# A change to a kernel

A Trainium2 kernel in raw Bass. Each change is traced through the code before it is run; then its result is given, and at the end why.

## The inputs

The reference program's inputs, by name, type and shape:

~~~text
x: float32 [32, 128, 128]
ctx_1024: float32 [32, 77, 128]
mask_1x1xSxS2_fk1: float32 [1, 1, 128, 77]
L0_attn_w_qkv: float32 [128, 3072]
L0_attn_w_gates: float32 [128, 16]
L0_attn_w_out: float32 [1024, 128]
L0_xattn_wq: float32 [128, 128]
L0_xattn_bq: float32 [128]
L0_xattn_wk: float32 [128, 128]
L0_xattn_bk: float32 [128]
L0_xattn_wv: float32 [128, 128]
L0_xattn_bv: float32 [128]
L0_xattn_wo: float32 [128, 128]
L0_xattn_bo: float32 [128]
L0_ffn_Wr: float32 [128, 8]
L0_ffn_W1: float32 [8, 128, 512]
L0_ffn_b1: float32 [8, 512]
L0_ffn_W2: float32 [8, 512, 128]
L0_ffn_b2: float32 [8, 128]
~~~

## The kernel

This version passes the check below. Parts that the changes do not touch are left out, as marked.

~~~python
from contextlib import ExitStack
import concourse.bass as bass
from concourse import mybir
ALU = mybir.AluOpType
ACT = mybir.ActivationFunctionType
AX = mybir.AxisListType
F32 = mybir.dt.float32
BF16 = mybir.dt.bfloat16
I32 = mybir.dt.int32
P = 128
B = 32
H, DH = 16, 64
INNER = H * DH
NCH = INNER // P
SOFTCAP = 50.0
S2 = 77
XD = P // H
NE, FF = 8, 512
NFC = FF // P
REGION = B * P + P
# ... lines 21 to 24 left out
EPS = 1e-5
HEAD_W = DH + 1
def head_of(wave, k):
    return 8 * (wave // 2) + 2 * k + wave % 2
class Chain:
    def __init__(self, eng, sem, per):
        self.eng, self.sem, self.per = eng, sem, per
    def start(self, batch):
        self.base, self.k = batch * self.per, 0
    def mark(self, ins):
        self.k += 1
        ins.then_inc(self.sem, 1)
    def need(self):
        self.eng.wait_ge(self.sem, self.base + self.k)
    def link(self, ins):
        self.mark(ins)
        self.need()
    def end(self):
        assert self.k == self.per, (self.k, self.per)
def at_least(eng, sem, value):
    if not isinstance(value, int) or value > 0:
        eng.wait_ge(sem, value)
def has(n, low, high):
    return not isinstance(n, int) or low <= n <= high
def run_steps(eng, step, early=lambda: None):
# ... lines 50 to 55 left out
    with eng.Fori(2, B // 2 - 1) as i:
        step(i, 0)
        step(i, 1)
    for i in (B // 2 - 1, B // 2):
        step(i, 0)
        step(i, 1)
def decoder_layer(nc, x, xT, ctxT, mask, w_qkv, w_gates, w_out, wq, bq, wk, bk, wv, bv, wo, bo,
# ... lines 63 to 65 left out
    with ExitStack() as ctx:
        def sb(name, shape, dt=F32):
            return ctx.enter_context(nc.sbuf_tensor(name, shape, dt))
        def sem(name):
            return ctx.enter_context(nc.semaphore(name))
        ps = ctx.enter_context(nc.psum_tensor("ps", [P, 8, 512], F32))
        wqkv_sb = sb("wqkv_sb", [P, 3 * INNER])
        wg_sb = sb("wg_sb", [P, H])
        wout_sb = sb("wout_sb", [P, NCH, P])
        wq_sb, wk_sb, wv_sb, wo_sb = (sb(f"{w}_sb", [P, P]) for w in ("wq", "wk", "wv", "wo"))
        bq_sb, bk_sb = sb("bq_sb", [P, 1]), sb("bk_sb", [P, 1])
        bv_sb, bo_sb = sb("bv_sb", [S2, P]), sb("bo_sb", [P, P])
# ... lines 78 to 80 left out
        mask_sb = sb("mask_sb", [P, S2])
        ident = sb("ident", [P, P])
        before = sb("before", [P, P])
        ones = sb("ones", [P, P])
        head_rows = sb("head_rows", [P, H])
        in_group = sb("in_group", [P, 4])
        before_b = sb("before_b", [P, P], BF16)
        ones_b = sb("ones_b", [P, P], BF16)
        falling = sb("falling", [P, NE])
        region_of = sb("region_of", [P, NE])
        half_neg = sb("half_neg", [P, 2])
        xT_sb = [sb(f"xT_sb{u}", [P, P]) for u in range(2)]
        x_sb = [sb(f"x_sb{u}", [P, P]) for u in range(2)]
        ctx_sb = [sb(f"ctx_sb{u}", [P, S2]) for u in range(2)]
        qT = [sb(f"qT{u}", [P, NCH, P]) for u in range(2)]
        kT = [sb(f"kT{u}", [P, NCH, P]) for u in range(2)]
        v1 = [sb(f"v1{u}", [P, H, HEAD_W]) for u in range(2)]
        probs = [sb(f"probs{g}", [P, 4, P]) for g in range(4)]
        gate_z, gate_e, gate_1, gate = (sb(f"gate_{s}", [P, H]) for s in ("z", "e", "1", "g"))
# ... lines 100 to 104 left out
        y2 = sb("y2", [P, P])
        bn = sb("bn", [P, 2, 6])
        mv = sb("mv", [P, 2, 2])
        var_eps = sb("var_eps", [P, 2])
        rstd = sb("rstd", [P, 2])
        x1 = [sb(f"x1_{u}", [P, P]) for u in range(2)]
        x1_bo = sb("x1_bo", [P, P])
        x1T = sb("x1T", [P, P])
        q1T = sb("q1T", [P, P])
        k_exp = sb("k_exp", [P, 4, S2])
        v_exp = sb("v_exp", [S2, H, 32])
        logits = sb("logits", [P, H, S2])
        lowest = sb("lowest", [P, H])
        xsum = sb("xsum", [P, H])
        xrec = sb("xrec", [P, H])
        xprobsT = sb("xprobsT", [S2, H, P])
        xattnT = sb("xattnT", [P, P])
# ... lines 122 to 128 left out
        r_first = sb("r_first", [P, 1])
        one_hot = sb("one_hot", [P, NE])
        one_hot_b = sb("one_hot_b", [P, NE], BF16)
# ... lines 132 to 159 left out
        bn3 = sb("bn3", [P, 6])
        mv3 = [sb(f"mv3_{k}", [P, 2]) for k in range(2)]
        var3 = sb("var3", [P, 1])
        rstd3 = [sb(f"rstd3_{k}", [P, 1]) for k in range(2)]
        x3 = [sb(f"x3_{k}", [P, P]) for k in range(4)]
        tok_i = [sb(f"tok_i{k}", [P, 1], I32) for k in range(4)]
        first_w, other_w, ffn_w, b_loaded = sem("first_w"), sem("other_w"), sem("ffn_w"), sem("b_loaded")
        xT_loaded = [sem(f"xT_loaded{u}") for u in range(2)]
        x_loaded = [sem(f"x_loaded{u}") for u in range(2)]
        ctx_loaded = [sem(f"ctx_loaded{u}") for u in range(2)]
        pool_const, dve_const = sem("pool_const"), sem("dve_const")
        proj_ready, qk_kept, v_kept = sem("proj_ready"), sem("qk_kept"), sem("v_kept")
        scores_ready, tanh_done, exp_done, causal_done = (
            sem("scores_ready"), sem("tanh_done"), sem("exp_done"), sem("causal_done"))
        av_ready, attn_kept = sem("av_ready"), sem("attn_kept")
# ... lines 175 to 186 stand in the diff
        y2_ready, y2_kept = sem("y2_ready"), sem("y2_kept")
        x2T_ready, x2T_kept = sem("x2T_ready"), sem("x2T_kept")
        router_ready, router_kept, r_exp_done = sem("router_ready"), sem("router_kept"), sem("r_exp_done")
        one_hot_done, place_ready, place_kept = sem("one_hot_done"), sem("place_ready"), sem("place_kept")
        row_done = sem("row_done")
        scattered = [sem(f"scattered{u}") for u in range(2)]
        dve_s, dve_x, dve_r, dve_t = sem("dve_s"), sem("dve_x"), sem("dve_r"), sem("dve_t")
        pool_ln = sem("pool_ln")
        pool_passed, dve_passed = sem("pool_passed"), sem("dve_passed")
        tail_done, tails_written, table_done = sem("tail_done"), sem("tails_written"), sem("table_done")
        b_split, b_placed = sem("b_split"), sem("b_placed")
        trow_loaded = [sem(f"trow_loaded{k}") for k in range(4)]
        xeT_ready, xeT_kept = sem("xeT_ready"), sem("xeT_kept")
        hid_ready, gelu_done = sem("hid_ready"), sem("gelu_done")
        hidT_ready, hidT_kept = sem("hidT_ready"), sem("hidT_kept")
        y3_ready, y3_kept = sem("y3_ready"), sem("y3_kept")
# ... lines 203 to 211 left out
        def _(sp):
            def load_batch(i, u):
                b = 2 * i + u
                if not (isinstance(b, int) and b < 2):
                    at_least(sp, gates_ready, b - 1)
                sp.dma_start(xT_sb[u][:], xT[:, bass.ds(b * P, P)]).then_inc(xT_loaded[u], 16)
                at_least(sp, qkv1_ready, b - 1)
                sp.dma_start(ctx_sb[u][:], ctxT[:, bass.ds(b * S2, S2)]).then_inc(ctx_loaded[u], 16)
# ... lines 220 to 223 left out
            sp.dma_start(xT_sb[0][:], xT[:, 0:P]).then_inc(xT_loaded[0], 16)
            sp.dma_start(wg_sb[:], w_gates).then_inc(first_w, 16)
            sp.dma_start(wout_sb[:], w_out.rearrange("(c p) d -> p c d", p=P)).then_inc(first_w, 16)
            sp.dma_start(xT_sb[1][:], xT[:, P:2 * P]).then_inc(xT_loaded[1], 16)
            for u in range(2):
                sp.dma_start(ctx_sb[u][:], ctxT[:, u * S2:(u + 1) * S2]).then_inc(ctx_loaded[u], 16)
                sp.dma_start(x_sb[u][:], x[u * P:(u + 1) * P, :]).then_inc(x_loaded[u], 16)
            for dst, src in ((wq_sb, wq), (wk_sb, wk), (wv_sb, wv), (wo_sb, wo), (bq_sb, bq), (bk_sb, bk),
                             (wr_sb, Wr), (mask_sb, mask)):
                sp.dma_start(dst[:], src).then_inc(other_w, 16)
            sp.dma_start(bv_sb[:], bv.partition_broadcast(S2)).then_inc(other_w, 16)
# ... lines 235 to 241 left out
            with sp.Fori(1, B // 2) as i:
# ... lines 243 to 250 left out
            sp.wait_ge(scattered[0], 16 * (B // 2))
            sp.wait_ge(scattered[1], 16 * (B // 2))
# ... lines 253 to 264 left out
        def _(pool):
# ... lines 266 to 277 left out
            const(pool.memset(half_neg[:], -0.5))
            const(pool.iota(falling[:], [[-1, NE]], base=NE, channel_multiplier=0,
# ... lines 280 to 291 left out
            const(select(ident[:], ident[:], [[-1, P]], ALU.is_equal, cm=1))
            const(select(before[:], before[:], [[1, P]], ALU.is_gt, cm=-1))
            const(select(head_rows[:], head_rows[:], [[-XD, H]], ALU.is_ge, cm=1))
            const(pool.memset(nobody_row[:, TOKEN:TOKEN + 1], NOBODY))
            for u in range(2):
                const(pool.iota(row[u][:, TOKEN:TOKEN + 1], [[0, 1]], base=(u - 2) * P, channel_multiplier=1,
                                allow_small_or_imprecise_dtypes=True))
            settle()
            const(select(head_rows[:], head_rows[:], [[XD, H]], ALU.is_ge, base=XD - 1, cm=-1))
            assert count[0] == N_POOL_CONST
            settle()
            pool.dma_start(scratch[NE * REGION:NE * REGION + P, :], nobody_row[:]).then_inc(tails_written, 16)
            def take_wait():
                pool.sem_inc(pool_passed, 1)
            def step(i, u):
                n = 2 * i + u
                m, r = n - 1, n - 2
                def causal(g):
# ... lines 310 to 315 stand in the diff
                    pool.tensor_tensor(x1_bo[:], x1[1 - u][:], bo_sb[:], ALU.add).then_inc(x1_bo_done, 1)
                if has(n, 0, B - 1):
                    causal(0)
                    causal(1)
# ... lines 320 to 345 stand in the diff
            for e in range(NE):
                pool.indirect_dma_start(scratch[0:NE * REGION, :], bass.IndirectOffsetOnAxis(tail_i[:, e:e + 1], 0),
                                        nobody_row[:], None).then_inc(tails_written, 16)
            def tile(jj, k):
                j = 4 * jj + k
                pool.wait_ge(stats3_done, j + 1)
                take_wait()
                pool.tensor_scalar(var3[:], mv3[k % 2][:, 1:2], EPS, None, ALU.add).then_inc(pool_3, 1)
                pool.wait_ge(pool_3, j + 1)
                take_wait()
                pool.tensor_tensor(rstd3[k % 2][:], var3[:], half_neg[:, 0:1], ALU.pow).then_inc(rstd3_done, 1)
                pool.wait_ge(x3_done, j + 1)
                take_wait()
                pool.indirect_dma_start(out_rows, bass.IndirectOffsetOnAxis(tok_i[k][:, 0:1], 0), x3[k][:], None,
                                        bounds_check=B * P - 1, oob_is_err=False).then_inc(out_written[k], 16)
# ... lines 361 to 364 left out
        def _(act):
            def step(i, u):
                n = 2 * i + u
                m, r = n - 1, n - 2
                def capped(g):
                    at_least(act, scores_ready, 4 * n + g + 1)
                    nc.scalar.activation(probs[g][:], ps[:, g % 2, :].rearrange("p (h i) -> p h i", h=4), ACT.Tanh,
                                         scale=1.0 / (DH ** 0.5 * SOFTCAP)).then_inc(tanh_done, 1)
                def exped(g):
                    act.wait_ge(tanh_done, 4 * n + g + 1)
                    nc.scalar.activation(probs[g][:], probs[g][:], ACT.Exp, scale=SOFTCAP).then_inc(exp_done, 1)
                if has(n, 0, B - 1):
                    capped(0)
                    capped(1)
                    exped(0)
                    exped(1)
                    at_least(act, gates_kept, n + 1)
                    nc.scalar.activation(gate_e[:], gate_z[:], ACT.Exp, scale=-1.0).then_inc(gate_exp_done, 1)
                if has(n, 0, B - 1):
                    capped(2)
                    capped(3)
                    exped(2)
                    exped(3)
                if has(n, 2, B + 1):
                    at_least(act, one_hot_done, r + 1)
# ... lines 390 to 400 stand in the diff
                        nc.scalar.copy(v1[1 - u][:, 8 * half:8 * half + 8, 0:DH],
                                       ps[:, 6 + half, :].rearrange("p (h d) -> p h d", d=DH)).then_inc(v_kept, 1)
                if has(n, 1, B):
                    for g in range(4):
                        at_least(act, xpT_ready, 4 * m + g + 1)
                        nc.scalar.copy(xprobsT[:, 4 * g:4 * g + 4, :],
                                       ps[0:S2, 2 + g, :].rearrange("p (h i) -> p h i", h=4)).then_inc(xpT_kept, 1)
            act.wait_ge(pool_const, N_POOL_CONST)
            run_steps(act, step)
            def gelu(j, k):
                act.wait_ge(hid_ready, j + 1)
                nc.scalar.activation(hid[k % 2][:], ps[:, 2 + k % 2, :], ACT.Gelu).then_inc(gelu_done, 1)
            def keep_hidT(j, k):
                act.wait_ge(hidT_ready, j + 1)
                nc.scalar.copy(hidT[k % 2][:], ps[:, 4 + k % 2, :].rearrange("p (c i) -> p c i", c=NFC)).then_inc(
                    hidT_kept, 1)
            gelu(0, 0)
            with act.Fori(0, NT // 4 - 1) as jj:
                for k in range(4):
                    keep_hidT(4 * jj + k, k)
                    gelu(4 * jj + k + 1, k + 1)
            for j in range(NT - 4, NT):
                keep_hidT(j, j)
                if j + 1 < NT:
# ... lines 425 to 431 stand in the diff
                m, r = n - 1, n - 2
                has_s, has_x, has_r, has_p = (has(n, 0, B - 1), has(n, 1, B), has(n, 2, B + 1), has(n, -1, B - 2))
                S.start(n)
                X.start(m)
                R.start(r)
                def keep_qk(j):
                    if has_p:
                        at_least(dve, proj_ready, 6 * (n + 1) + j + 1)
                        bank, dst = (2, 3, 6, 7)[j], (qT, kT)[j // 2][1 - u]
                        dve.tensor_copy(dst[:, 4 * (j % 2):4 * (j % 2) + 4, :],
                                        ps[:, bank, :].rearrange("p (c t) -> p c t", c=4)).then_inc(qk_kept, 1)
                av_out = ps[:, 0:2, 0:4 * HEAD_W].rearrange("p g (k d) -> p g k d", d=HEAD_W)
                def over_sums(half):
                    at_least(dve, av_ready, 2 * n + half + 1)
                    S.mark(dve.reciprocal(rsum[:], av_out[:, :, :, DH]))
                def with_gates(half):
                    g = gate[:, 8 * half:8 * half + 8].rearrange("p (k g) -> p g k", g=2)
                    S.need()
                    S.mark(dve.tensor_tensor(rgate[:], rsum[:], g, ALU.mult))
                def normalise(half):
                    dst = attn[:, 512 * half:512 * half + 512].rearrange("p (k g d) -> p g k d", g=2, d=DH)
                    S.need()
                    dve.tensor_tensor(dst, av_out[:, :, :, 0:DH],
                                      rgate[:].unsqueeze(3).broadcast_to([P, 2, 4, DH]),
                                      ALU.mult).then_inc(attn_kept, 1)
                def masked(g):
                    at_least(dve, xscores_ready, 4 * m + g + 1)
                    dve.scalar_tensor_tensor(logits[:, 4 * g:4 * g + 4, :],
                                             ps[:, 2 + g, 0:4 * S2].rearrange("p (h k) -> p h k", h=4),
                                             -(XD ** -0.5), mask_sb[:].unsqueeze(1).broadcast_to([P, 4, S2]),
                                             ALU.mult, ALU.add).then_inc(xscores_kept, 1)
# ... lines 463 to 473 stand in the diff
                if has_x:
                    dve.tensor_scalar(x1[1 - u][:], y1[:], mv[:, 0, 0:1], rstd[:, 0:1], ALU.subtract,
                                      ALU.mult).then_inc(x1_done, 1)
                if has_r:
                    at_least(dve, scattered[u], 16 * (i - 1))
                    dve.tensor_scalar(row[u][:, 0:P], y2[:], mv[:, 1, 0:1], rstd[:, 1:2], ALU.subtract,
                                      ALU.mult).then_inc(x2_done, 1)
                keep_qk(1)
                if has_x:
                    at_least(dve, x1T_ready, m + 1)
                    dve.tensor_copy(x1T[:], ps[:, 4, 0:P]).then_inc(x1T_kept, 1)
                if has_r:
                    at_least(dve, x2T_ready, r + 1)
                    dve.tensor_copy(x2T[:], ps[:, 5, 0:P]).then_inc(x2T_kept, 1)
                keep_qk(2)
                if has_r:
                    at_least(dve, router_ready, r + 1)
                    lg = ps[:, 5, 0:NE]
                    R.mark(dve.tensor_reduce(r_max[:], lg, AX.X, ALU.max))
                if has_s:
                    at_least(dve, gate_exp_done, n + 1)
                    S.mark(dve.tensor_scalar(gate_1[:], gate_e[:], 1.0, None, ALU.add))
                if has_r:
                    R.need()
                    R.mark(dve.tensor_scalar(r_low[:], lg, r_max[:, 0:1], None, ALU.subtract))
                    R.mark(dve.scalar_tensor_tensor(r_key[:], lg, r_max[:, 0:1], falling[:], ALU.is_equal, ALU.mult))
                if has_s:
                    S.need()
                    S.mark(dve.reciprocal(gate[:], gate_1[:]))
                if has_r:
                    R.need()
                    R.mark(dve.tensor_reduce(r_first[:], r_key[:], AX.X, ALU.max))
# ... lines 506 to 523 stand in the diff
                    at_least(dve, place_ready, r + 1)
                    R.mark(dve.tensor_tensor(r_at[:], ps[:, 5, P:P + NE], placed[:], ALU.add))
                if has_s:
                    with_gates(0)
                if has_r:
                    R.need()
                    dve.tensor_tensor(placed[:], ps[:, 5, P + NE:P + 2 * NE], placed[:], ALU.add).then_inc(place_kept, 1)
                if has_s:
                    normalise(0)
                if has_x:
                    masked(0)
                if has_r:
                    dve.wait_ge(one_hot_done, r + 1)
                    R.mark(dve.tensor_tensor(r_pos[:], r_at[:], one_hot[:], ALU.mult))
                if has_x:
# ... lines 539 to 541 left out
                if has_r:
                    R.need()
                    R.mark(dve.tensor_reduce(pos_f[:], r_pos[:], AX.X, ALU.add))
                if has_x:
                    masked(3)
                if has_r:
                    R.need()
                    R.mark(dve.tensor_copy(pos_i[u][:], pos_f[:]))
                if has_x:
                    minimum(1)
                keep_qk(3)
                if has_r:
                    R.mark(dve.tensor_scalar(row[u][:, TOKEN:TOKEN + 1], row[u][:, TOKEN:TOKEN + 1], 2.0 * P, None,
                                             ALU.add))
                    dve.wait_ge(r_exp_done, r + 1)
                    R.need()
                    dve.reciprocal(row[u][:, PROB:PROB + 1], r_sum[:]).then_inc(row_done, 1)
                if has_x:
                    over_xsums(0)
                if has_s:
                    over_sums(1)
                    with_gates(1)
# ... lines 564 to 569 stand in the diff
                        dve.tensor_copy(attnT[:, 4 * k:4 * k + 4, :],
                                        ps[:, k, :].rearrange("p (c i) -> p c i", c=4)).then_inc(attnT_kept, 1)
                if has_s:
                    at_least(dve, y_ready, n + 1)
                    dve.wait_ge(x_loaded[u], 16 * (i + 1))
                    dve.tensor_tensor(y1[:], ps[:, 2, 0:P], x_sb[u][:], ALU.add).then_inc(y_kept, 1)
# ... lines 576 to 598 stand in the diff
                dve.wait_ge(b_loaded, 32)
                for w in range(2):
                    T.link(dve.tensor_copy(b_part[w][0][:], b_in[w][:]))
                    T.link(dve.tensor_tensor(b_rest[w][:], b_in[w][:], b_part[w][0][:], ALU.subtract))
                    T.link(dve.tensor_copy(b_part[w][1][:], b_rest[w][:]))
                    T.link(dve.tensor_tensor(b_rest[w][:], b_rest[w][:], b_part[w][1][:], ALU.subtract))
                    T.link(dve.tensor_copy(b_part[w][2][:], b_rest[w][:]))
                dve.memset(ones_3[:], 1.0).then_inc(b_split, 1)
            v_diag = bass.AP(v_exp[:].tensor, v_exp[:].offset, [list(v_exp[:].ap[0]), [P, 4], [32 + XD, 4], [1, XD]])
            dve.wait_ge(pool_const, N_POOL_CONST)
            dve.tensor_reduce(in_group[:], head_rows[:, :].rearrange("p (g k) -> p k g", g=4), AX.X,
                              ALU.add).then_inc(dve_const, 1)
            dve.wait_ge(other_w, 16 * N_OTHER)
            dve.tensor_scalar(mask_sb[:], mask_sb[:], 1.0e9, None, ALU.mult).then_inc(dve_const, 1)
            dve.tensor_copy(before_b[:], before[:]).then_inc(dve_const, 1)
            dve.tensor_copy(ones_b[:], ones[:]).then_inc(dve_const, 1)
# ... lines 615 to 618 left out
            dve.wait_ge(place_kept, B)
            T.link(dve.tensor_scalar(tail_i[:], placed[:], part_f[:, 0:1], None, ALU.add))
            T.link(dve.tensor_tensor(n_rows[:], placed[:], region_of[:], ALU.subtract))
            dve.sem_inc(tail_done, 1)
            T.link(dve.tensor_scalar(n_tiles_i[:], n_rows[:], P - 1.0, None, ALU.add))
            T.link(dve.tensor_scalar(n_tiles_i[:], n_tiles_i[:], P.bit_length() - 1, None, ALU.logical_shift_right))
            T.link(dve.tensor_copy(n_tiles[:], n_tiles_i[:]))
            T.link(dve.tensor_tensor_scan(tile_end[:], ones[:, 0:NE], n_tiles[:], 0.0, ALU.mult, ALU.add))
            def over_tiles(t):
                return t[0:1, :].unsqueeze(1).broadcast_to([1, NT + 1, NE])
            T.link(dve.tensor_tensor(past[:], tile_no[:], over_tiles(tile_end), ALU.is_ge))
            T.link(dve.tensor_reduce(t_exp[:], past[:], AX.X, ALU.add))
            T.link(dve.tensor_tensor(past[:], past[:], over_tiles(n_tiles), ALU.mult))
            T.link(dve.tensor_reduce(t_start[:], past[:], AX.X, ALU.add))
            T.link(dve.tensor_tensor(t_row[:], tile_no[:, :, 0], t_start[:], ALU.subtract))
            T.link(dve.tensor_scalar(t_start[:], t_exp[:], float(REGION), None, ALU.mult))
            T.link(dve.scalar_tensor_tensor(t_row[:], t_row[:], float(P), t_start[:], ALU.mult, ALU.add))
            dve.tensor_scalar(row_at[:], t_row[:], float(NE * REGION), None, ALU.min).then_inc(table_done, 1)
            dve.tensor_scalar(exp_at[:], t_exp[:], NE - 1.0, None, ALU.min).then_inc(table_done, 1)
            T.end()
# ... lines 639 to 641 left out
            def residual(j, k, jj):
                dve.wait_ge(y3_ready, j + 1)
                at_least(dve, x3_done, j - 1)
                dve.scalar_tensor_tensor(y3[k % 2][:], ps[:, 6 + k % 2, 0:P], trow[k][:, PROB:PROB + 1],
                                         trow[k][:, 0:P], ALU.mult, ALU.add).then_inc(y3_kept, 1)
# ... lines 647 to 649 left out
                dve.bn_stats(bn3[:], y3[k % 2][:]).then_inc(dve_3, 1)
                dve.wait_ge(dve_3, j + 1)
                dve.sem_inc(dve_passed, 1)
                dve.bn_aggr(mv3[k % 2][:], bn3[:]).then_inc(stats3_done, 1)
            def norm3(j, k):
                dve.wait_ge(rstd3_done, j + 1)
                dve.tensor_scalar(x3[k][:], y3[k % 2][:], mv3[k % 2][:, 0:1], rstd3[k % 2][:, 0:1], ALU.subtract,
                                  ALU.mult).then_inc(x3_done, 1)
# ... lines 658 to 677 left out
        def _(pe):
            mm, tr = pe.matmul, pe.transpose
            def step(i, u):
                n = 2 * i + u
                m, r = n - 1, n - 2
                has_s, has_x, has_r, has_p = (has(n, 0, B - 1), has(n, 1, B), has(n, 2, B + 1), has(n, -1, B - 2))
                def scores(g):
                    if g == 0:
                        at_least(pe, qk_kept, 4 * (n + 1))
                        at_least(pe, attnT_kept, 2 * n)
                    else:
                        at_least(pe, tanh_done, 4 * n + 2)
                    for k in range(4):
                        for w in range(2):
                            h = head_of(g + w, k)
                            rows = slice(DH * (h % 2), DH * (h % 2) + DH)
                            last = mm(ps[:, w, k * P:(k + 1) * P], kT[u][rows, h // 2, :], qT[u][rows, h // 2, :],
                                      start=True, stop=True)
                            if k == 3:
                                last.then_inc(scores_ready, 1)
                def project(j, chunk=None):
                    if not has_p:
                        return
                    bank = (2, 3, 6, 7, 6, 7)[j]
                    xt = xT_sb[1 - u]
                    if j == 0:
# ... lines 704 to 712 stand in the diff
                        at_least(pe, qk_kept, 4 * (n + 1) + 4)
                    if j < 4:
                        for c in range(4) if chunk is None else (chunk,):
                            e = (j // 2) * INNER + (4 * (j % 2) + c) * P
                            last = mm(ps[:, bank, c * P:(c + 1) * P], wqkv_sb[:, e:e + P], xt[:], start=True, stop=True)
                    else:
                        e = 2 * INNER + 512 * (j - 4)
                        last = mm(ps[:, bank, :], xt[:], wqkv_sb[:, e:e + 512], start=True, stop=True)
                    if chunk is None or chunk == 3:
                        last.then_inc(proj_ready, 1)
                def weigh(half):
                    if half == 0:
                        at_least(pe, tanh_done, 4 * n + 4)
                        at_least(pe, v_kept, 2 * (n + 1))
                    else:
                        at_least(pe, attn_kept, 2 * n + 1)
                    for w in range(2):
                        g = 2 * half + w
                        at_least(pe, causal_done, 4 * n + g + 1)
                        for k in range(4):
                            last = mm(ps[:, w, k * HEAD_W:(k + 1) * HEAD_W], probs[g][:, k, :],
                                      v1[u][:, head_of(g, k), :], start=True, stop=True)
                    last.then_inc(av_ready, 1)
                def transpose_probs(half):
                    at_least(pe, xnorm_done, 2 * m + half + 1)
                    for g in (2 * half, 2 * half + 1):
                        at_least(pe, xscores_kept, 4 * m + g + 1)
                        for k in range(4):
                            last = tr(ps[0:S2, 2 + g, k * P:(k + 1) * P], logits[:, 4 * g + k, :], ident[:])
                        last.then_inc(xpT_ready, 1)
                if has_s:
# ... lines 744 to 749 stand in the diff
                    scores(2)
                if has_x:
                    at_least(pe, xpT_kept, 4 * (n - 2) + 3)
                    at_least(pe, x1_done, m + 1)
                    tr(ps[:, 4, 0:P], x1[1 - u][:], ident[:]).then_inc(x1T_ready, 1)
                if has_r:
                    at_least(pe, xpT_kept, 4 * (n - 1))
                    at_least(pe, x2_done, r + 1)
                    tr(ps[:, 5, 0:P], row[u][:, 0:P], ident[:]).then_inc(x2T_ready, 1)
                project(2)
                if has_r:
                    at_least(pe, x2T_kept, r + 1)
# ... lines 762 to 768 stand in the diff
                    mm(ps[:, 7, P:P + S2], wk_sb[:], ctx_sb[1 - u][:], start=True, stop=True)
                    mm(ps[0:S2, 7, 2 * P:3 * P], ctx_sb[1 - u][:], wv_sb[:], start=True,
# ... lines 771 to 781 stand in the diff
                    if has_x:
                        if has_p and g < 2:
                            at_least(pe, qk_kept, 4 * (n + 1) + g + 1)
                        elif g == 0:
# ... lines 786 to 803 stand in the diff
                        for c in range(4):
                            last = tr(ps[:, w, c * P:(c + 1) * P], attn[:, (4 * w + c) * P:(4 * w + c + 1) * P],
# ... lines 806 to 811 stand in the diff
                        at_least(pe, xpT_kept, 4 * m + 1)
                    elif has_p:
                        at_least(pe, qk_kept, 4 * (n + 1) + 1)
                    for c in range(NCH):
                        at_least(pe, attnT_kept, 2 * n + c // 4 + 1)
# ... lines 817 to 825 stand in the diff
                        at_least(pe, v_kept, 2 * (n + 1) + 1)
                    for k in range(4):
                        for c in range(4):
# ... lines 829 to 839 stand in the diff
            pe.wait_ge(other_w, 16 * N_OTHER)
            run_steps(pe, step)
            def T(j, k, jj):
                pe.wait_ge(trow_loaded[k], 16 * (jj + 1))
                at_least(pe, xeT_kept, j - 1)
                tr(ps[:, k % 2, 0:P], trow[k][:, 0:P], ident[:]).then_inc(xeT_ready, 1)
            def hidden(j, k, e):
                pe.wait_ge(xeT_kept, j + 1)
                at_least(pe, gelu_done, j - 1)
                mm(ps[:, 2 + k % 2, :], ones_3[:], b1_3[:, bass.ds(e * FF, FF)], start=True, stop=False)
                mm(ps[:, 2 + k % 2, :], xeT[k % 2][:], w1_sb[:, bass.ds(e * FF, FF)], start=False,
                   stop=True).then_inc(hid_ready, 1)
            def hidden_T(j, k):
                pe.wait_ge(gelu_done, j + 1)
                at_least(pe, hidT_kept, j - 1)
                for c in range(NFC):
                    last = tr(ps[:, 4 + k % 2, c * P:(c + 1) * P], hid[k % 2][:, c * P:(c + 1) * P], ident[:])
                last.then_inc(hidT_ready, 1)
            def output(j, k, e):
                pe.wait_ge(hidT_kept, j + 1)
                at_least(pe, y3_kept, j - 1)
                mm(ps[:, 6 + k % 2, 0:P], ones_3[:], b2_3[:, bass.ds(e * P, P)], start=True, stop=False)
                for c in range(NFC):
                    last = mm(ps[:, 6 + k % 2, 0:P], hidT[k % 2][:, c, :], w2_sb[:, bass.ds(e * FF + c * P, P)],
                              start=False, stop=(c == NFC - 1))
                last.then_inc(y3_ready, 1)
# ... lines 866 to 873 left out
            def four(jj, last):
                e = [expert(4 * jj + k) for k in range(4 if last else 5)]
                for k in range(4):
                    j = 4 * jj + k
                    if not last or k < 2:
                        T(j + 2, (k + 2) % 4, jj + (k + 2) // 4)
                    hidden_T(j, k)
                    if not last or k < 3:
# ... lines 882 to 887 left out
_OUT = (B, P, P)
def kernel(x, ctx_1024, mask_1x1xSxS2_fk1, L0_attn_w_qkv, L0_attn_w_gates, L0_attn_w_out,
# ... lines 890 to 896 left out
    arrays = {
        "x": x.reshape(B * P, P),
        "xT": x.transpose(2, 0, 1).reshape(P, B * P),
        "ctxT": ctx.transpose(2, 0, 1).reshape(P, B * S2),
        "mask": np.asarray(mask_1x1xSxS2_fk1).reshape(P, S2),
# ... lines 902 to 917 left out
~~~

## The check

Each version is built for the chip and then run in the instruction-level simulator with its race detector on. The run must end, and the outputs must be finite and agree with the reference within bounds. A version can fail by a data race, a semaphore race, a deadlock, NaN or inf, wrong values, a read of memory that it has not written, or a refusal by the build. The simulator fills memory that was never written with NaN and refuses most reads of bytes that still belong to an earlier tile. The race detector takes semaphore waits and drains, with what follows from them, as order. Queue order serves between TensorE's matmuls and transposes, except in the row-tile case below; on another engine it does not order a compute instruction's write after an earlier compute instruction's read, whatever the distance. It also counts as data races, when nothing orders them, two engines on one PSUM bank and 32-partition quadrant, reads included; two matmuls from different row tiles of one tiling mode into one bank and quadrant; and two Pool instructions in which different Q7 cores both read or both write the same 16 partitions, the cores being counted from each operand's start partition. A wait on an engine's compute instruction covers its earlier compute instructions. Most reads of SBUF or PSUM bytes last written under another tensor's name are refused, padding included.

## Change 1, to the kernel above

~~~diff
--- before.py
+++ after.py
@@ -175,12 +175,12 @@
         attnT_ready, attnT_kept = sem("attnT_ready"), sem("attnT_kept")
         y_ready, y_kept = sem("y_ready"), sem("y_kept")
         gates_ready, gates_kept, gate_exp_done = sem("gates_ready"), sem("gates_kept"), sem("gate_exp_done")
-        stats_done, rstd_done = sem("stats_done"), sem("rstd_done")
+        stats1_done, stats2_done, rstd_done = sem("stats1_done"), sem("stats2_done"), sem("rstd_done")
         x1_done, x1_bo_done, x2_done = sem("x1_done"), sem("x1_bo_done"), sem("x2_done")
         x1T_ready, x1T_kept = sem("x1T_ready"), sem("x1T_kept")
         qkv1_ready, qkv1_kept = sem("qkv1_ready"), sem("qkv1_kept")
         xscores_ready, xscores_kept = sem("xscores_ready"), sem("xscores_kept")
-        lowest_done, xexp_done = sem("lowest_done"), sem("xexp_done")
+        lowest_done, shifted, xexp_done = sem("lowest_done"), sem("shifted"), sem("xexp_done")
         xrec_done, xnorm_done = sem("xrec_done"), sem("xnorm_done")
         xpT_ready, xpT_kept = sem("xpT_ready"), sem("xpT_kept")
         xav_ready, xattnT_kept = sem("xav_ready"), sem("xattnT_kept")
@@ -310,6 +310,18 @@
                     at_least(pool, exp_done, 4 * n + g + 1)
                     take_wait()
                     select(probs[g][:], probs[g][:], [[0, 4], [1, P]], ALU.is_ge, cm=-1).then_inc(causal_done, 1)
+                if has(n, 1, B + 1):
+                    a, z = (0 if has(n, 1, B) else 1), (2 if has(n, 2, B + 1) else 1)
+                    if has(n, 1, B):
+                        at_least(pool, stats1_done, m + 1)
+                        take_wait()
+                    if has(n, 2, B + 1):
+                        at_least(pool, stats2_done, r + 1)
+                        take_wait()
+                    pool.tensor_scalar(var_eps[:, a:z], mv[:, a:z, 1], EPS, None, ALU.add).then_inc(pool_ln, 1)
+                    pool.wait_ge(pool_ln, n)
+                    take_wait()
+                    pool.tensor_tensor(rstd[:, a:z], var_eps[:, a:z], half_neg[:, a:z], ALU.pow).then_inc(rstd_done, 1)
                 if has(n, 1, B):
                     at_least(pool, x1_done, m + 1)
                     take_wait()
@@ -320,26 +332,16 @@
                     causal(2)
                     causal(3)
                 if has(n, 1, B):
-                    for half in range(2):
-                        heads = slice(8 * half, 8 * half + 8)
-                        at_least(pool, xrec_done, 2 * m + half + 1)
-                        take_wait()
-                        pool.tensor_tensor(logits[:, heads, :], logits[:, heads, :],
-                                           xrec[:, heads].unsqueeze(2).broadcast_to([P, H // 2, S2]),
-                                           ALU.mult).then_inc(xnorm_done, 1)
+                    at_least(pool, xrec_done, 2 * m + 1)
+                    take_wait()
+                    pool.tensor_tensor(logits[:, 0:H // 2, :], logits[:, 0:H // 2, :],
+                                       xrec[:, 0:H // 2].unsqueeze(2).broadcast_to([P, H // 2, S2]),
+                                       ALU.mult).then_inc(xnorm_done, 1)
                 if has(n, 2, B + 1):
                     at_least(pool, row_done, r + 1)
                     take_wait()
                     pool.indirect_dma_start(scratch[0:NE * REGION, :], bass.IndirectOffsetOnAxis(pos_i[u][:, 0:1], 0),
                                             row[u][:], None).then_inc(scattered[u], 16)
-                if has(n, 0, B):
-                    a, z = (0 if has(n, 0, B - 1) else 1), (2 if has(n, 1, B) else 1)
-                    at_least(pool, stats_done, 2 * n + 1 if has(n, 0, B - 1) else 2 * B)
-                    take_wait()
-                    pool.tensor_scalar(var_eps[:, a:z], mv[:, a:z, 1], EPS, None, ALU.add).then_inc(pool_ln, 1)
-                    pool.wait_ge(pool_ln, n + 1)
-                    take_wait()
-                    pool.tensor_tensor(rstd[:, a:z], var_eps[:, a:z], half_neg[:, a:z], ALU.pow).then_inc(rstd_done, 1)
             pool.wait_ge(other_w, 16 * N_OTHER)
             run_steps(pool, step)
             pool.wait_ge(tail_done, 1)
@@ -390,11 +392,16 @@
                     nc.scalar.activation(r_exp[:], r_low[:], ACT.Exp, accum_out=r_sum[:]).then_inc(r_exp_done, 1)
                 for half in range(2):
                     if has(n, 1, B):
-                        at_least(act, lowest_done, 2 * m + half + 1)
-                        for h in range(8 * half, 8 * half + 8):
-                            last = nc.scalar.activation(logits[:, h, :], logits[:, h, :], ACT.Exp,
-                                                        bias=lowest[:, h:h + 1], scale=-1.0,
-                                                        accum_out=xsum[:, h:h + 1])
+                        if half == 0:
+                            at_least(act, lowest_done, m + 1)
+                            for h in range(H // 2):
+                                last = nc.scalar.activation(logits[:, h, :], logits[:, h, :], ACT.Exp,
+                                                            bias=lowest[:, h:h + 1], scale=-1.0,
+                                                            accum_out=xsum[:, h:h + 1])
+                        else:
+                            at_least(act, shifted, m + 1)
+                            last = nc.scalar.activation(logits[:, H // 2:H, :], logits[:, H // 2:H, :], ACT.Exp,
+                                                        scale=-1.0)
                         last.then_inc(xexp_done, 1)
                     if has(n, -1, B - 2):
                         at_least(act, proj_ready, 6 * (n + 1) + 5 + half)
@@ -425,7 +432,7 @@
                     gelu(j + 1, j + 1)
         @block.vector
         def _(dve):
-            S, X, R = Chain(dve, dve_s, 7), Chain(dve, dve_x, 1), Chain(dve, dve_r, 9)
+            S, X, R = Chain(dve, dve_s, 7), Chain(dve, dve_x, 2), Chain(dve, dve_r, 10)
             T = Chain(dve, dve_t, 10 + 13)
             def step(i, u):
                 n = 2 * i + u
@@ -463,11 +470,34 @@
                 def minimum(half):
                     heads = slice(8 * half, 8 * half + 8)
                     dve.wait_ge(xscores_kept, 4 * m + 2 * half + 2)
-                    dve.tensor_reduce(lowest[:, heads], logits[:, heads, :], AX.X, ALU.min).then_inc(lowest_done, 1)
+                    low = dve.tensor_reduce(lowest[:, heads], logits[:, heads, :], AX.X, ALU.min)
+                    if half == 0:
+                        low.then_inc(lowest_done, 1)
+                    else:
+                        X.link(low)
+                        dve.tensor_tensor(logits[:, heads, :], logits[:, heads, :],
+                                          lowest[:, heads].unsqueeze(2).broadcast_to([P, H // 2, S2]),
+                                          ALU.subtract).then_inc(shifted, 1)
                 def over_xsums(half):
                     heads = slice(8 * half, 8 * half + 8)
                     dve.wait_ge(xexp_done, 2 * m + half + 1)
+                    if half == 1:
+                        X.mark(dve.tensor_reduce(xsum[:, heads], logits[:, heads, :], AX.X, ALU.add))
+                        X.need()
                     dve.reciprocal(xrec[:, heads], xsum[:, heads]).then_inc(xrec_done, 1)
+                    if half == 1:
+                        dve.wait_ge(xrec_done, 2 * m + 2)
+                        dve.tensor_tensor(logits[:, heads, :], logits[:, heads, :],
+                                          xrec[:, heads].unsqueeze(2).broadcast_to([P, H // 2, S2]),
+                                          ALU.mult).then_inc(xnorm_done, 1)
+                if has_r:
+                    at_least(dve, y2_ready, r + 1)
+                    dve.wait_ge(x1_bo_done, r + 1)
+                    dve.tensor_tensor(y2[:], ps[:, 7, 0:P], x1_bo[:], ALU.add).then_inc(y2_kept, 1)
+                    dve.wait_ge(y2_kept, r + 1)
+                    R.link(dve.bn_stats(bn[:, 1, :], y2[:]))
+                    dve.sem_inc(dve_passed, 1)
+                    dve.bn_aggr(mv[:, 1, :], bn[:, 1, :]).then_inc(stats2_done, 1)
                 keep_qk(0)
                 if has(n, 1, B + 1):
                     at_least(dve, rstd_done, n)
@@ -506,18 +536,17 @@
                 if has_x:
                     at_least(dve, qkv1_ready, m + 1)
                     dve.tensor_scalar(q1T[:], ps[:, 7, 0:P], bq_sb[:, 0:1], None, ALU.add)
-                if has_r:
-                    R.need()
-                    dve.tensor_scalar(one_hot_b[:], falling[:], r_first[:, 0:1], None, ALU.is_equal)
-                    dve.tensor_scalar(one_hot[:], falling[:], r_first[:, 0:1], None,
-                                      ALU.is_equal).then_inc(one_hot_done, 1)
-                if has_x:
                     dve.scalar_tensor_tensor(k_exp[:], ps[:, 7, P:P + S2].unsqueeze(1).broadcast_to([P, 4, S2]),
                                              bk_sb[:, 0:1], in_group[:].unsqueeze(2).broadcast_to([P, 4, S2]),
                                              ALU.add, ALU.mult)
                     dve.tensor_tensor(v_diag, ps[0:S2, 7, 2 * P:3 * P].rearrange("p (c h d) -> p c h d", c=4, h=4),
                                       bv_sb[:, :].rearrange("p (c h d) -> p c h d", c=4, h=4),
                                       ALU.add).then_inc(qkv1_kept, 1)
+                if has_r:
+                    R.need()
+                    dve.tensor_scalar(one_hot_b[:], falling[:], r_first[:, 0:1], None, ALU.is_equal)
+                    dve.tensor_scalar(one_hot[:], falling[:], r_first[:, 0:1], None,
+                                      ALU.is_equal).then_inc(one_hot_done, 1)
                 if has_s:
                     over_sums(0)
                 if has_r:
@@ -564,6 +593,8 @@
                     normalise(1)
                 if has_x:
                     over_xsums(1)
+                if has_x:
+                    X.end()
                 if has_s:
                     for k in range(2):
                         at_least(dve, attnT_ready, 2 * n + k + 1)
@@ -576,23 +607,14 @@
                     dve.wait_ge(y_kept, n + 1)
                     S.link(dve.bn_stats(bn[:, 0, :], y1[:]))
                     dve.sem_inc(dve_passed, 1)
-                    dve.bn_aggr(mv[:, 0, :], bn[:, 0, :]).then_inc(stats_done, 1)
+                    dve.bn_aggr(mv[:, 0, :], bn[:, 0, :]).then_inc(stats1_done, 1)
                     S.end()
+                if has_x:
+                    at_least(dve, xav_ready, m + 1)
+                    dve.tensor_copy(xattnT[:], ps[:, 6, 0:P]).then_inc(xattnT_kept, 1)
                 if has_p:
                     at_least(dve, gates_ready, n + 2)
-                    dve.tensor_copy(gate_z[:], ps[:, 7, P:P + H]).then_inc(gates_kept, 1)
-                if has_x:
-                    at_least(dve, xav_ready, m + 1)
-                    dve.tensor_copy(xattnT[:], ps[:, 6, 0:P]).then_inc(xattnT_kept, 1)
-                if has_x:
-                    at_least(dve, y2_ready, m + 1)
-                    dve.wait_ge(x1_bo_done, m + 1)
-                    dve.tensor_tensor(y2[:], ps[:, 7, 0:P], x1_bo[:], ALU.add).then_inc(y2_kept, 1)
-                    dve.wait_ge(y2_kept, m + 1)
-                    X.link(dve.bn_stats(bn[:, 1, :], y2[:]))
-                    dve.sem_inc(dve_passed, 1)
-                    dve.bn_aggr(mv[:, 1, :], bn[:, 1, :]).then_inc(stats_done, 1)
-                    X.end()
+                    dve.tensor_copy(gate_z[:], ps[:, 3, 0:H]).then_inc(gates_kept, 1)
                 if has_r:
                     R.end()
             def split_biases():
@@ -704,9 +726,8 @@
                         pe.wait_ge(xT_loaded[1 - u], 16 * (i + u + 1))
                         at_least(pe, y_kept, n)
                     elif j == 1:
+                        at_least(pe, gates_kept, n + 1)
                         at_least(pe, xpT_kept, 4 * (n - 2) + 2)
-                    elif j == 3:
-                        at_least(pe, gates_kept, n + 1)
                     elif j == 4:
                         at_least(pe, qk_kept, 4 * (n + 1) + 3)
                     elif j == 5:
@@ -744,6 +765,10 @@
                     if isinstance(n, int) and n < 2:
                         pe.wait_ge(v_kept, 2 * (n + 1))
                     scores(0)
+                if has_r:
+                    at_least(pe, v_kept, 2 * min(n + 1, B))
+                    at_least(pe, xattnT_kept, r + 1)
+                    mm(ps[:, 7, 0:P], xattnT[:], wo_sb[:], start=True, stop=True).then_inc(y2_ready, 1)
                 project(0)
                 project(1)
                 if has_s:
@@ -762,7 +787,6 @@
                     mm(ps[:, 5, 0:NE], x2T[:], wr_sb[:], start=True, stop=True).then_inc(router_ready, 1)
                 if has_x:
                     at_least(pe, y2_kept, n - 1)
-                    at_least(pe, gates_kept, min(n + 1, B))
                     at_least(pe, x1T_kept, m + 1)
                     at_least(pe, ctx_loaded[1 - u], 16 * (i + u))
                     mm(ps[:, 7, 0:P], wq_sb[:], x1T[:], start=True, stop=True)
@@ -771,11 +795,6 @@
                        stop=True).then_inc(qkv1_ready, 1)
                 if has_s:
                     weigh(0)
-                if has_r:
-                    at_least(pe, one_hot_done, r + 1)
-                    mm(ps[:, 5, P:P + NE], before_b[:], one_hot_b[:], start=True, stop=True)
-                    mm(ps[:, 5, P + NE:P + 2 * NE], ones_b[:], one_hot_b[:], start=True,
-                       stop=True).then_inc(place_ready, 1)
                 if has_x:
                     at_least(pe, qkv1_kept, m + 1)
                 for g in range(4):
@@ -786,18 +805,22 @@
                             at_least(pe, y_kept, min(n, B))
                         elif g == 1:
                             at_least(pe, xpT_kept, 4 * (n - 2) + 2)
+                            at_least(pe, gates_kept, B)
                         elif g == 3 and has_r:
                             at_least(pe, place_kept, r + 1)
                         rows = slice(32 * g, 32 * g + 32)
                         mm(ps[:, 2 + g, 0:4 * S2], q1T[rows, :], k_exp[rows, :, :].rearrange("p h k -> p (h k)"),
                            start=True, stop=True).then_inc(xscores_ready, 1)
                     project(3, g)
+                    if has_r and g == 0:
+                        at_least(pe, one_hot_done, r + 1)
+                        mm(ps[:, 5, P:P + NE], before_b[:], one_hot_b[:], start=True, stop=True)
+                        mm(ps[:, 5, P + NE:P + 2 * NE], ones_b[:], one_hot_b[:], start=True,
+                           stop=True).then_inc(place_ready, 1)
                 project(4)
                 if has_s:
                     weigh(1)
                 project(5)
-                if has_x:
-                    transpose_probs(0)
                 if has_s:
                     at_least(pe, attn_kept, 2 * n + 2)
                     for w in range(2):
@@ -806,6 +829,7 @@
                                       ident[:])
                         last.then_inc(attnT_ready, 1)
                 if has_x:
+                    transpose_probs(0)
                     transpose_probs(1)
                 if has_s:
                     if has_x:
@@ -817,9 +841,6 @@
                         last = mm(ps[:, 2, 0:P], attnT[:, c, :], wout_sb[:, c, :], start=(c == 0),
                                   stop=(c == NCH - 1))
                     last.then_inc(y_ready, 1)
-                if has_p:
-                    at_least(pe, v_kept, 2 * (n + 1) + 2)
-                    mm(ps[:, 7, P:P + H], xT_sb[1 - u][:], wg_sb[:], start=True, stop=True).then_inc(gates_ready, 1)
                 if has_x:
                     at_least(pe, xpT_kept, 4 * m + 4)
                     if has_p:
@@ -829,11 +850,10 @@
                             last = mm(ps[32 * c:32 * c + 32, 6, 0:P], v_exp[:, 4 * c + k, :],
                                       xprobsT[:, 4 * c + k, :], start=(k == 0), stop=(k == 3))
                     last.then_inc(xav_ready, 1)
-                if has_x:
-                    at_least(pe, xattnT_kept, m + 1)
-                    if has_p:
-                        at_least(pe, gates_kept, n + 2)
-                    mm(ps[:, 7, 0:P], xattnT[:], wo_sb[:], start=True, stop=True).then_inc(y2_ready, 1)
+                if has_p:
+                    if not has_x:
+                        at_least(pe, qk_kept, 4 * (n + 1) + 2)
+                    mm(ps[:, 3, 0:H], xT_sb[1 - u][:], wg_sb[:], start=True, stop=True).then_inc(gates_ready, 1)
             pe.wait_ge(first_w, 16 * N_FIRST)
             pe.wait_ge(pool_const, N_POOL_CONST)
             pe.wait_ge(dve_const, N_DVE_CONST)
~~~

### Trace

1. Hunks in order.
 - Semaphores: `stats_done` splits into `stats1_done` and `stats2_done`; `shifted` is new.
 - Pool: the `var_eps`/`rstd` block moves to the start of the step, before the `x1_bo` add and `causal(0)`, and runs for n = 1..B+1. The `logits` normalise keeps heads 0..7 only.
 - ACT: half 1 becomes one Exp over heads 8..15, waiting `shifted`.
 - DVE: chains become X 2 and R 10. `minimum(1)` also subtracts. `over_xsums(1)` also reduces and multiplies, incrementing `xnorm_done`. The y2 block moves to the start of the next step. `one_hot` moves behind `v_diag`. `gate_z` reads bank 3 after the `xattnT` copy.
 - PE: the y2 matmul moves behind `scores(0)` of the next step. The gate matmul moves to bank 3 at the end of the step. The place matmuls move into g == 0. `transpose_probs(0)` moves behind the attn transposes.

2. Chain counts. X marks `low` of half 1 and the `xsum` reduce, so 2, and `X.end()` follows both. R marks bn_stats, r_max, r_low, r_key, r_first, r_at, r_pos, pos_f, pos_i and the TOKEN add, so 10. S loses and gains nothing. The asserts hold.

3. Pool statistics. `pool_ln` rises once per step from n = 1, so `pool.wait_ge(pool_ln, n)` fits: 1 at n = 1, 33 at n = B+1. At n = 1, a:z is 0:1; at n = 2 it is 0:2; at n = 33 it is 1:2. `stats1_done` ≥ m+1 comes from the end of DVE step n-1, and `stats2_done` ≥ r+1 from the start of DVE step n. Does Pool overwrite `var_eps` while its earlier pow still reads it? DVE waits `rstd_done` ≥ n before x1, and the next stats increment follows that wait, so the path Pool, DVE, Pool orders the pair. DVE's rewrite of `mv` and `bn[:, 1]` also follows `rstd_done`; its own earlier reads of `mv` are passed through `x1T_ready` and `x2T_ready`.

4. y2 move. At n = 2, r = 0: PE waits `xattnT_kept` ≥ 1, incremented at the end of DVE step 1. Bank 7 was last read by the ACT v copy, covered by `v_kept` ≥ 2·3 = 6. DVE reads `x1_bo` after `x1_bo_done` ≥ 1. Pool rewrites `x1_bo` in step 2 after `x1_done` ≥ 2, which stands behind y2 on DVE. The qkv1 matmul into bank 7 waits `y2_kept` ≥ n-1 = 1. At n = 1 there is no r, and the kept `pe.wait_ge(v_kept, 2 * (n + 1))` gives 4. At n = 33 the value is `min(34, 32)` doubled, 64, which is reached.

5. Bank 6. The removed `xattnT_kept` wait at the end of the step protected the bank. `project(2)` of the next step now stands behind the moved matmul's `xattnT_kept` ≥ r+1, the copy of step n-1. The xav matmuls still wait `v_kept` ≥ 2(n+1)+1.

6. Gates in bank 3. With x, `xpT_kept` ≥ 4m+4 clears ACT's reads; without x (n = -1, 0), `qk_kept` ≥ 4(n+1)+2 clears `keep_qk(1)`. The next writer `project(1)` waits `gates_kept` ≥ n+1. At n = 31 and 32 there is no projection, and g == 1 waits `gates_kept` ≥ B. The swapped DVE copies match PE's order of xav, then gates.

7. Place matmuls. Could they deadlock? DVE does `qkv1_kept`, then `one_hot_done`, then `over_sums(0)`, which needs `weigh(0)`, already ahead on PE. PE then does g = 0, place, g = 1, 2, and g = 3 after `place_kept`, which DVE reaches before `masked(3)`. At n = 33 the g loop still runs with `has_r`. There is no cycle. Bank 5 was read as `lg` before `one_hot_done`, so it is free.

8. Half 1 of softmax. `low` is linked before the subtract; ACT waits `shifted` ≥ m+1. Exp with scale -1 gives exp(lowest - logit), the intended sign. The reduce follows `xexp_done` ≥ 2m+2, the reciprocal follows `X.need()`, and the multiply follows `xrec_done` ≥ 2m+2. These operands are SBUF fp32 on VectorE and legal.

9. Who now increments `xnorm_done`? Two engines: Pool's half 0 `ALU.mult).then_inc(xnorm_done, 1)`, and DVE's half 1 multiply with the same increment. PE waits `at_least(pe, xnorm_done, 2 * m + half + 1)`. Before, both came from Pool in order, so 2m+1 named half 0.

10. Is DVE's increment ordered behind Pool's? Take n = 1, m = 0. Pool runs `causal(2)`, `causal(3)`, then waits `xrec_done` ≥ 1 and multiplies heads 0..7. DVE after `over_xsums(0)` runs `over_sums(1)`, which waits `av_ready` ≥ 4. That rests on `causal_done` ≥ 8, the Pool instructions in front of the half 0 multiply, so it says nothing of the multiply. `with_gates(1)` and `normalise(1)` wait on `dve_s`. `over_xsums(1)` waits ACT's `xexp_done` ≥ 2, `dve_x` and its own `xrec_done` ≥ 2. No wait on Pool's multiply stands there.

11. So `xnorm_done` ≥ 1 in `transpose_probs(0)` can be met by Pool's increment or by DVE's. Does a different wait on PE cover it? Ahead stand `attn_kept` ≥ 2n+2 (DVE) and, inside, `xscores_kept` (DVE); neither follows Pool's multiply. Only `transpose_probs(1)` waits 2m+2, and it is behind the reads of heads 0..7. If DVE finishes first, PE transposes `logits` heads 0..7 while Pool writes them, so a data race hangs on the same gap. The pattern repeats in every step from n = 1 to 32. The Trainium skill's overview says the engines run in parallel and synchronise only through semaphores, so their speeds give no order.

12. Ranking. Counts, banks and cycles closed. The fault is the shared `xnorm_done`: two unordered increments from Pool and DVE, with a wait for the first of them. That ambiguity exists on every schedule, while the early read of unnormalised heads needs DVE to overtake Pool. The forecast is a report of a semaphore race on `xnorm_done` at n = 1, with the data race on `logits` as the less likely first name.

Verdict before the run: it fails with a semaphore race (chance of passing: 5 in 100).

### Result

The version failed with a semaphore race.

~~~text
SemaphoreRace: DVE (I-1266) increments semaphore 144:xnorm_done from 1 to 2 and is not ordered after PE (I-2611)'s wait for it >= 1, which can be met by Pool (I-356) (incremented it to 1) and also by this update: on hardware the wait may pass after either.
~~~

## Trying a fix

Steps 9 to 11 found it: `xnorm_done` goes 0 to 1 by Pool (I-356) and 1 to 2 by DVE (I-1266), unordered against PE's (I-2611) wait for 1. Each half needs its own count; DVE's multiply gets `xnorm1_done`, which adds no wait to DVE.

~~~diff
--- before.py
+++ after.py
@@ -182,5 +182,5 @@
         xscores_ready, xscores_kept = sem("xscores_ready"), sem("xscores_kept")
         lowest_done, shifted, xexp_done = sem("lowest_done"), sem("shifted"), sem("xexp_done")
-        xrec_done, xnorm_done = sem("xrec_done"), sem("xnorm_done")
+        xrec_done, xnorm_done, xnorm1_done = sem("xrec_done"), sem("xnorm_done"), sem("xnorm1_done")
         xpT_ready, xpT_kept = sem("xpT_ready"), sem("xpT_kept")
         xav_ready, xattnT_kept = sem("xav_ready"), sem("xattnT_kept")
@@ -490,5 +490,5 @@
                         dve.tensor_tensor(logits[:, heads, :], logits[:, heads, :],
                                           xrec[:, heads].unsqueeze(2).broadcast_to([P, H // 2, S2]),
-                                          ALU.mult).then_inc(xnorm_done, 1)
+                                          ALU.mult).then_inc(xnorm1_done, 1)
                 if has_r:
                     at_least(dve, y2_ready, r + 1)
@@ -756,5 +756,5 @@
                     last.then_inc(av_ready, 1)
                 def transpose_probs(half):
-                    at_least(pe, xnorm_done, 2 * m + half + 1)
+                    at_least(pe, (xnorm_done, xnorm1_done)[half], m + 1)
                     for g in (2 * half, 2 * half + 1):
                         at_least(pe, xscores_kept, 4 * m + g + 1)
~~~

Each semaphore now rises once per step with `has_x`, from one engine, and `m + 1` names this step's multiply for either half. PE therefore reads heads 0 to 7 behind Pool and heads 8 to 15 behind DVE. One more semaphore is taken. The remaining risk is a second fault in the moved y2, gate or place work, hidden by the first report; the banks and counts recounted there close, so a pass is likely. Chance of passing: 85 in 100.

The patched version passed the check.

The patched version passed, so the semaphore race is gone and no second fault showed in the simulator; it was not run on a chip. The patch cures the fault: `xnorm_done` is now raised by Pool alone and `xnorm1_done` by DVE alone, and PE waits for the one whose half it transposes. It adds no wait and gives up no part of the change, at the price of one more semaphore.

## Why change 1 failed

Before the change Pool alone raised `xnorm_done`, for half 0 and then half 1, so in `at_least(pe, xnorm_done, 2 * m + half + 1)` the count 2m+1 named half 0.

The rule that decides the case comes from the message: a wait must not be satisfiable by either of two unordered increments. Where every increment adds 1, as here, one that the wait did not count is safe only when it is ordered after the wait or after the increments that the wait counted.

The printed code holds no such order, and a chip can be harmed: if DVE came first, PE could read heads 0 to 7 before or during Pool's normalisation (not run).

The trace in hindsight. The forecast before the first run was right, in the kind of failure and in the semaphore. Steps 9 to 11 decided it, and they hold. The recounts hold too: X has 2 marks, R has 10, `pool_ln` reaches 33, `v_kept` ends at 64, and `av_ready` ≥ 4 rests on `causal_done` ≥ 8.

The data race on `logits` heads 0 to 7, which the trace named as less likely, hangs on the same gap; the patched version lacks it, because PE's wait for half 0 can be met by Pool alone. Its pass also supports the closings of steps 2 to 8 in the simulator, since the patch changes only the declaration, DVE's increment and PE's wait.

To carry over. When a change lets more than one engine raise a counting semaphore, check every wait for an intermediate count. Where every increment adds 1, then unless each increment that the wait does not count is ordered after that wait, or after the increments that it counts, the count no longer says which work is done.
